# A change to a kernel

A Trainium2 kernel in raw Bass. Each change is traced through the code before it is run; then its result is given, and at the end why.

## The inputs

The reference program's inputs, by name, type and shape:

~~~text
x: float32 [64, 128, 256]
ctx_1024: float32 [64, 128, 256]
mask_BxS2_ik0: int32 [64, 128]
g_xattn: float32 [1]
g_ffn: float32 [1]
L0_xattn_Wq: float32 [256, 256]
L0_xattn_bq: float32 [256]
L0_xattn_Wk: float32 [256, 256]
L0_xattn_bk: float32 [256]
L0_xattn_Wv: float32 [256, 256]
L0_xattn_bv: float32 [256]
L0_ffn_Wg: float32 [8, 256]
L0_ffn_W1: float32 [8, 512, 256]
L0_ffn_W2: float32 [8, 256, 512]
L0_ffn_W3: float32 [8, 512, 256]
~~~

## The kernel

This version passes the check below. Parts that the changes do not touch are left out, as marked.

~~~python
from contextlib import ExitStack
import numpy as np
import concourse.bass as bass
from concourse import mybir
F32 = mybir.dt.float32
BF16 = mybir.dt.bfloat16
FP16 = mybir.dt.float16
F32R = mybir.dt.float32r
I32 = mybir.dt.int32
U32 = mybir.dt.uint32
ALU = mybir.AluOpType
ACT = mybir.ActivationFunctionType
AX_X = mybir.AxisListType.X
P = 128
D = 256
HEADS = 16
DH = 16
GB = 4
GT = GB * P
KD = D // P
VW = 32
# ... lines 22 to 24 left out
E = 8
F = 512
ROW = D + E
# ... lines 28 to 32 left out
A_K, B_K = SPLIT + 1, SPLIT + 3
# ... lines 34 to 36 left out
OT_AT = 2
R_AT, ST_AT = P, 2 * P
class Batch:
    def __init__(self, k, s, total):
        self.k, self.s, self.total = k + s // 8, s % 8, total
    def back(self, n):
        return Batch(self.k, self.s - n, self.total)
    @property
    def ok(self):
        return not isinstance(self.k, int) or 0 <= 8 * self.k + self.s < self.total
    def times(self, n, more=0):
        return self.k * (8 * n) + (self.s * n + more)
    def turn(self, ring, n, more=0):
        return self.k * (8 // ring * n) + (self.s // ring * n + more)
    @property
    def tok(self):
        return self.k * (8 * P) + self.s * P
    @property
    def j(self):
        return self.s % GB
    @property
    def group(self):
        return Group(self.k, self.s // GB, self.total // GB)
class Group:
    def __init__(self, k, p, total):
        self.k, self.p, self.total = k + p // 2, p % 2, total
    def on(self, n):
        return Group(self.k, self.p + n, self.total)
# ... lines 65 to 67 left out
    def times(self, n, more=0):
        return self.k * (2 * n) + (self.p * n + more)
    def turn(self, n, more=0):
# ... lines 71 to 77 left out
def wait(eng, sem, value):
    if not isinstance(value, int) or value > 0:
        eng.wait_ge(sem, value)
class Chain:
    def __init__(self, eng, sem, base=0, passed=None):
        self.eng, self.sem, self.base, self.n, self.passed = eng, sem, base, 0, passed
    def link(self, ins):
        ins.then_inc(self.sem, 1)
        self.n += 1
        self.eng.wait_ge(self.sem, self.base + self.n)
        if self.passed is not None and not isinstance(self.base, int):
            self.eng.sem_inc(self.passed, 1)
def attention(nc, ctx, w, x, ctx_t, mask, g_x, wq, bq, wk, bk, wv, bv, wg_t, out, rows, scores_t,
              mask_bias):
    n_tok = x.shape[0]
    NB = n_tok // P
    NG = NB // GB
# ... lines 95 to 98 left out
    def bank(name, dt=F32):
        return ctx.enter_context(nc.psum_tensor(name, [P, 512], dt))
    ident, passed = w["ident"], w["passed"]
# ... lines 102 to 107 left out
    mask_nat = sb("mask_nat", [NB, P], I32)
    bias_nat = sb("bias_nat", [NB, P], BF16)
    x_in = [sb(f"x_in{p}", [P, GB, D]) for p in range(2)]
    c_t = [sb(f"c_t{p}", [P, KD, GT]) for p in range(2)]
    mask_b = [sb(f"mask_b{p}", [P, GT], I32) for p in range(2)]
    stats1, mv1 = sb("stats1", [P, GB, 6]), sb("mv1", [P, GB, 2])
    v1, y1, t1, nm1 = sb("v1", [P, GB]), sb("y1", [P, GB]), sb("t1", [P, GB]), sb("nm1", [P, GB])
    xn, xn_t = sb("xn", [P, GB, D]), sb("xn_t", [P, KD, GT])
# ... lines 116 to 119 left out
    v_aug = [sb(f"v_aug{p}", [P, GB, HEADS, VW]) for p in range(2)]
# ... lines 121 to 125 left out
    x_res = [sb(f"x_res{p}", [P, GB, D]) for p in range(2)]
    x2 = [sb(f"x2_{p}", [P, GB, D]) for p in range(2)]
    stats2 = sb("stats2", [P, 6])
    mv2 = [sb(f"mv2_{p}", [P, GB, 2]) for p in range(2)]
    v2, y2, t2 = sb("v2", [P, GB]), sb("y2", [P, GB]), sb("t2", [P, GB])
    nm2 = sb("nm2", [P, GB])
    row = [sb(f"row{p}", [P, GB, ROW]) for p in range(2)]
    xn2_t = sb("xn2_t", [P, KD, GT])
    s_t = sb("s_t", [P, P])
    a_ps = [bank(f"a_ps{i}") for i in range(2)]
    b_ps = [bank(f"b_ps{i}") for i in range(2)]
    pv_ps = bank("pv_ps")
    f_ps = bank("f_ps")
    m_ps = bank("m_ps")
    o_ps = bank("o_ps")
    s_wq, s_wk, s_wv, s_misc = sem("s_wq"), sem("s_wk"), sem("s_wv"), sem("s_misc")
    s_ones, s_zero, s_rows1 = sem("s_ones"), sem("s_zero"), sem("s_rows1")
    s_bias, s_bias_st, s_gx = sem("s_bias"), sem("s_bias_st"), sem("s_gx")
    s_x = [sem(f"s_x{p}") for p in range(2)]
    s_c = [sem(f"s_c{p}") for p in range(2)]
    s_mv1, s_ln1, s_xn = sem("s_mv1"), sem("s_ln1"), sem("s_xn")
    s_st1 = sem("s_st1")
    f_done = sem("f_done")
    f_free = [sem(f"f_free{i}") for i in range(2)]
    q_hi, q_mid, q_lo = sem("q_hi"), sem("q_mid"), sem("q_lo")
    k_hi, k_r, k_mid, k_lo = sem("k_hi"), sem("k_r"), sem("k_mid"), sem("k_lo")
    s_q = [sem(f"s_q{p}") for p in range(2)]
    s_k = [sem(f"s_k{p}") for p in range(2)]
    a_done, max_done = sem("a_done"), sem("max_done")
    mt_done, nhi_done, nmid_done = sem("mt_done"), sem("nhi_done"), sem("nmid_done")
    s_m = [sem(f"s_m{i}") for i in range(2)]
    b_done, exp_done, pv_done, pv_out = sem("b_done"), sem("exp_done"), sem("pv_done"), sem("pv_out")
    ot_done, rd_done, ot_out, x2_done, st2_done, mv2_done, ln2 = (
        sem("ot_done"), sem("rd_done"), sem("ot_out"), sem("x2_done"), sem("st2_done"), sem("mv2_done"), sem("ln2"))
    xn2_done, xt2_done, xt2_out = sem("xn2_done"), sem("xt2_done"), sem("xt2_out")
    r_done, r_out, st_done, st_out = sem("r_done"), sem("r_out"), sem("st_done"), sem("st_out")
    s_res = [sem(f"s_res{p}") for p in range(2)]
    s_out = [sem(f"s_out{p}") for p in range(2)]
    s_row = [sem(f"s_row{p}") for p in range(2)]
    s_sc = sem("s_sc")
    def steps(eng, step):
        for g in range(4):
            for j in range(GB):
                step(eng, Batch(g // 2, 4 * (g % 2) + j, NB))
        with eng.Fori(2, NG // 2 - 1, 1) as k:
            for s in range(2 * GB):
                step(eng, Batch(k, s, NB))
        for g in range(NG - 2, NG + 4):
            for j in range(GB):
# ... lines 175 to 196 stand in the diff
            def load_const(dst, src, ready):
                sp.dma_start(dst, src).then_inc(ready, 16)
            def square(m):
                return m.rearrange("(k p) n -> p k n", p=P)
            def over_rows(v):
                return v.rearrange("(a n) -> a n", a=1).to_broadcast([P, v.shape[0]])
            def load_x(g):
                if g.ok:
                    wait(sp, s_xn, g.times(4, -4))
                    sp.sem_inc(passed, 1)
                    sp.dma_start(x_in[g.p][:], x[bass.ds(g.tok, GT), :].rearrange("(t p) d -> p t d", p=P)).then_inc(s_x[g.p], 16)
            def load_c(g):
                if g.ok:
                    wait(sp, f_done, g.times(8, -8))
                    sp.sem_inc(passed, 1)
                    wait(sp, f_free[1], g.times(4, -5))
                    sp.sem_inc(passed, 1)
                    sp.dma_start(c_t[g.p][:], ctx_t[:, bass.ds(g.tok, GT)].rearrange("(k p) t -> p k t", p=P)).then_inc(s_c[g.p], 16)
                    sp.dma_start(mask_b[g.p][:], mask.rearrange("b (a s) -> a (b s)", a=1)[:, bass.ds(g.tok, GT)].to_broadcast([P, GT])).then_inc(s_c[g.p], 16)
            def stacked(st, r):
                return st[r:SPLIT:len(Q_ROWS), :, :].rearrange("d (h k) t -> d h (k t)", k=KD)
            def flat(parts, part):
                return parts[:, part, :, :].rearrange("p k t -> p (k t)")
            def stack_q(g):
                if not g.ok:
                    return
                wait(sp, b_done, g.times(16, -16))
                for part, ready in ((HI, q_hi), (MID, q_mid), (LO, q_lo)):
                    sp.wait_ge(ready, g.times(2, 2))
                    for r, have in enumerate(Q_ROWS):
                        if have == part:
                            sp.dma_start(stacked(q_st[g.p], r), flat(q_part, part)).then_inc(s_q[g.p], 16)
            def stack_k(g):
                if not g.ok:
                    return
                wait(sp, b_done, g.times(16, -16))
                sp.sem_inc(passed, 1)
                sp.dma_start(k_st[g.p][MASK_ROW:MASK_ROW + 1, :, :],
                             mask_bias[0:1, bass.ds(g.tok, GT)].unsqueeze(1).to_broadcast([1, HEADS, GT])).then_inc(s_k[g.p], 16)
                for part, ready in ((HI, k_hi), (MID, k_mid), (LO, k_lo)):
                    sp.wait_ge(ready, g.times(2, 2))
                    for r, have in enumerate(K_ROWS):
                        if have == part:
                            sp.dma_start(stacked(k_st[g.p], r), flat(k_part, part)).then_inc(s_k[g.p], 16)
            def residual(g):
                if g.ok:
# ... lines 243 to 245 left out
            def max_rows(b):
                if b.ok:
                    sp.wait_ge(nmid_done, b.times(1, 1))
                    for i in range(2):
                        r = MAX_ROW + i
                        sp.dma_start(q_st[b.group.p][r:r + 1, :, b.j * P:(b.j + 1) * P], neg_m[b.s % 2][:, i, :]).then_inc(s_m[b.s % 2], 16)
            def store_x2(g):
                if g.ok:
                    sp.wait_ge(x2_done, g.times(4, 4))
                    sp.sem_inc(passed, 1)
                    sp.dma_start(out[bass.ds(g.tok, GT), :].rearrange("(t p) d -> p t d", p=P), x2[g.p][:]).then_inc(s_out[g.p], 16)
            def store_scores(g):
                if g.ok:
                    sp.wait_ge(r_out, g.times(1, 1))
                    sp.sem_inc(passed, 1)
                    sp.dma_start(scores_t[:, bass.ds(g.tile, P)], s_t[:]).then_inc(s_sc, 16)
            def store_rows(g):
                if g.ok:
                    sp.wait_ge(st_out, g.times(1, 1))
                    sp.sem_inc(passed, 1)
                    sp.dma_start(rows[bass.ds(g.tok, GT), :].rearrange("(t p) d -> p t d", p=P), row[g.p][:]).then_inc(s_row[g.p], 16)
            load_x(Group(0, 0, NG))
            load_const(wq_sb[:], square(wq), s_wq)
            load_const(bq_sb[:], bq, s_wq)
            load_c(Group(0, 0, NG))
            load_const(mask_nat[:], mask, s_misc)
            load_const(wk_sb[:], square(wk), s_wk)
            load_const(bk_sb[:], bk, s_wk)
            load_const(wv_sb[:], square(wv), s_wv)
            load_const(bv_sb[:], over_rows(bv), s_wv)
            load_x(Group(0, 1, NG))
            sp.wait_ge(s_ones, 1)
            for p in range(2):
                load_const(q_st[p][MASK_ROW:MASK_ROW + 1, :, :], ones_bf[:], s_rows1)
                for i in range(2):
                    load_const(k_st[p][MAX_ROW + i:MAX_ROW + i + 1, :, :], ones_bf[:], s_rows1)
            sp.wait_ge(s_bias, 1)
            sp.dma_start(mask_bias.rearrange("a (b s) -> (a b) s", s=P), bias_nat[:]).then_inc(s_bias_st, 16)
            sp.wait_ge(s_bias_st, 16)
            stack_q(Group(0, 0, NG))
            sp.wait_ge(s_zero, 3)
            load_const(wg_sb[:, :, 0:E], square(wg_t), s_misc)
            load_const(gx_raw[:], over_rows(g_x), s_misc)
            load_c(Group(0, 1, NG))
            stack_k(Group(0, 0, NG))
            def step(sp, b):
                g = b.group
                if b.j == 0:
                    residual(g)
                    load_x(g.on(2))
                    load_c(g.on(2))
# ... lines 297 to 305 stand in the diff
            steps(sp, step)
            for p in range(2):
                sp.wait_ge(s_out[p], 16 * (NG // 2))
                sp.wait_ge(s_row[p], 16 * (NG // 2))
            sp.wait_ge(s_sc, 16 * NG)
            sp.wait_ge(s_rows1, 16 * 6)
        @block.gpsimd
        def _(pool):
            for p in range(2):
                pool.memset(v_aug[p][:], 0.0).then_inc(s_zero, 1)
            pool.memset(wg_sb[:], 0.0).then_inc(s_zero, 1)
            pool.memset(ident[:], 0.0).then_inc(w["s_id"], 1)
            pool.wait_ge(w["s_id"], 1)
            pool.affine_select(out=ident[:], in_=ident[:], compare_op=ALU.not_equal, fill=1.0, base=0,
                               pattern=[[-1, P]], channel_multiplier=1).then_inc(w["s_id"], 1)
            def rsqrt(c, var, v, y, t):
                c.link(pool.tensor_scalar(v[:], var, EPS, None, ALU.add))
                c.link(pool.tensor_scalar(y[:].bitcast(I32), v[:].bitcast(I32), -0.5, MAGIC, ALU.mult, ALU.add))
                for _ in range(3):
                    c.link(pool.tensor_tensor(t[:], y[:], y[:], ALU.mult))
                    c.link(pool.tensor_tensor(t[:], t[:], v[:], ALU.mult))
                    c.link(pool.tensor_scalar(t[:], t[:], -0.5, 1.5, ALU.mult, ALU.add))
                    c.link(pool.tensor_tensor(y[:], y[:], t[:], ALU.mult))
            def scales(c, mv, v, y, t, nm):
                rsqrt(c, mv[:, :, 1], v, y, t)
                c.link(pool.tensor_tensor(t[:], mv[:, :, 0], y[:], ALU.mult))
                c.link(pool.tensor_scalar(nm[:], t[:], -1.0, None, ALU.mult))
                assert c.n == LN_OPS
            def ln1(g):
                if g.ok:
                    pool.wait_ge(s_mv1, g.times(4, 4))
                    wait(pool, s_xn, g.times(4))
                    pool.sem_inc(passed, 1)
                    scales(Chain(pool, s_ln1, g.times(LN_OPS), passed), mv1, v1, y1, t1, nm1)
            def ln2_scales(g):
                if g.ok:
                    pool.wait_ge(mv2_done, g.times(4, 4))
                    wait(pool, xn2_done, g.times(4))
                    pool.sem_inc(passed, 1)
                    scales(Chain(pool, ln2, g.times(LN_OPS), passed), mv2[g.p], v2, y2, t2, nm2)
            def split_q(g, m):
                if g.ok:
                    pool.wait_ge(q_mid, g.times(2, m + 1))
                    pool.tensor_tensor(q_part[:, LO, m, :], q_rest[:, m, :], q_part[:, MID, m, :], ALU.subtract).then_inc(q_lo, 1)
            def rest_k(g, m):
                if g.ok:
                    pool.wait_ge(k_hi, g.times(2, m + 1))
# ... lines 353 to 365 left out
            def step(pool, b):
                g = b.group
# ... lines 368 to 379 left out
        def _(act):
            def f_wait(g, u):
                act.wait_ge(f_done, g.times(8, u + 1))
            def xn_t_out(g, k):
                if g.ok:
                    f_wait(g, k)
                    act.activation(xn_t[:, k, :], f_bank(g, k)[:], ACT.Copy).then_inc(f_free[k], 1)
            def hi_q(g, m):
                if g.ok:
                    f_wait(g, 2 + m)
                    if m == 0:
                        last = g.on(-1)
                        wait(act, s_q[last.p], last.turn(Q_SENT, Q_SENT))
                    act.activation(q_part[:, HI, m, :], f_bank(g, m)[:], ACT.Identity, bias=bq_sb[:, m:m + 1]).then_inc(q_hi, 1)
            def mid_q(g, m):
                if g.ok:
                    act.wait_ge(f_free[m], g.times(4, 2))
                    act.activation(q_part[:, MID, m, :], q_rest[:, m, :], ACT.Copy).then_inc(q_mid, 1)
            def hi_k(g, m):
                if g.ok:
                    act.wait_ge(f_free[m], g.times(4, 3))
                    if m == 0:
                        last = g.on(-1)
                        wait(act, s_k[last.p], last.turn(K_SENT, K_SENT))
                    act.activation(k_part[:, HI, m, :], k_val[:, m, :], ACT.Copy).then_inc(k_hi, 1)
            def mid_k(g, m):
                if g.ok:
                    act.wait_ge(k_r, g.times(2, m + 1))
                    act.activation(k_part[:, MID, m, :], k_rest[:, m, :], ACT.Copy).then_inc(k_mid, 1)
            def normalise(g, ts):
                if g.ok:
                    act.wait_ge(s_ln1, g.times(LN_OPS, LN_OPS))
                    wait(act, f_done, g.times(8, -6))
                    act.wait_ge(s_x[g.p], g.turn(16, 16))
                    for t in ts:
                        act.activation(xn[:, t, :], x_in[g.p][:, t, :], ACT.Identity, bias=nm1[:, t:t + 1],
                                       scale=y1[:, t:t + 1]).then_inc(s_xn, 1)
            def exp(b, q):
                if b.ok:
                    act.wait_ge(b_done, b.times(4, q + 1))
                    if q == 0:
                        wait(act, pv_done, b.times(1, -1))
                    act.activation(p_t[b.s % 2][:, 4 * q:4 * q + 4, :], b_ps[q % 2][:].rearrange("p (h s) -> p h s", s=P),
                                   ACT.Exp, scale=SCALE).then_inc(exp_done, 1)
            def neg_hi(b):
                if b.ok:
                    act.wait_ge(mt_done, b.times(1, 1))
                    wait(act, s_m[b.s % 2], b.turn(2, 32))
                    act.activation(neg_m[b.s % 2][:, 0, :], m_ps[0:HEADS, 0:P], ACT.Copy, scale=-1.0).then_inc(nhi_done, 1)
            def pv_copy(b):
                if b.ok:
                    act.wait_ge(pv_done, b.times(1, 1))
                    wait(act, ot_done, b.times(1, -1))
                    act.activation(o_t[b.s % 2][:], pv_ps[:].rearrange("p (a s) -> p a s", s=P), ACT.Copy).then_inc(pv_out, 1)
            def normalise2(g, ts):
                if g.ok:
                    act.wait_ge(ln2, g.times(LN_OPS, LN_OPS))
                    wait(act, s_row[g.p], g.turn(16))
                    for t in ts:
                        act.activation(row[g.p][:, t, 0:D], x2[g.p][:, t, :], ACT.Identity, bias=nm2[:, t:t + 1],
                                       scale=y2[:, t:t + 1]).then_inc(xn2_done, 1)
            def xt2_copy(g, k):
# ... lines 442 to 448 stand in the diff
                    wait(act, s_sc, g.times(16))
                    wait(act, st_done, g.times(1))
                    act.activation(s_t[:], m_ps[:, R_AT:R_AT + P], ACT.Copy).then_inc(r_out, 1)
            act.wait_ge(s_wq, 32)
            g = Group(0, 0, NG)
            normalise(g, range(GB))
            for k in range(KD):
                xn_t_out(g, k)
            for m in range(KD):
                hi_q(g, m)
                mid_q(g, m)
            for m in range(KD):
                hi_k(g, m)
                mid_k(g, m)
            normalise(Group(0, 1, NG), range(GB))
            act.wait_ge(s_misc, 16 * 3)
            act.activation(gx[:], gx_raw[:], ACT.Tanh).then_inc(s_gx, 1)
            def step(act, b):
                g, f = b.group, b.group.on(1)
                exp(b.back(3), 3)
                if b.j == 0:
                    xn_t_out(f, 0)
                if b.j == 1:
                    hi_q(f, 0)
# ... lines 473 to 482 stand in the diff
                    normalise(g.on(2), (0, 1))
                exp(b.back(2), 0)
                exp(b.back(2), 1)
                if b.j == 1:
                    mid_q(f, 0)
                if b.j == 2:
                    mid_k(f, 0)
                if b.j == 0:
                    xn_t_out(f, 1)
                if b.j == 1:
# ... lines 493 to 505 stand in the diff
                if b.j == 2:
                    mid_k(f, 1)
            steps(act, step)
        @block.vector
        def _(dve):
            dve.memset(ones_bf[:], 1.0).then_inc(s_ones, 1)
            def stats(g, ts):
                if not g.ok:
                    return
                dve.wait_ge(s_x[g.p], g.turn(16, 16))
                wait(dve, s_ln1, g.times(LN_OPS))
                for t in ts:
                    dve.bn_stats(stats1[:, t, :], x_in[g.p][:, t, :]).then_inc(s_st1, 1)
                dve.wait_ge(s_st1, g.times(4, ts[-1] + 1))
                dve.sem_inc(passed, 1)
                for t in ts:
                    dve.bn_aggr(mv1[:, t, :], stats1[:, t, :]).then_inc(s_mv1, 1)
            def rest_q(g, m):
                if g.ok:
                    dve.wait_ge(q_hi, g.times(2, m + 1))
                    wait(dve, q_lo, g.times(2, m - 1))
                    dve.scalar_tensor_tensor(out=q_rest[:, m, :], in0=f_bank(g, m)[:], scalar=bq_sb[:, m:m + 1],
                                             in1=q_part[:, HI, m, :], op0=ALU.add, op1=ALU.subtract).then_inc(f_free[m], 1)
            def make_k(g, m):
                if g.ok:
                    dve.wait_ge(f_done, g.times(8, 5 + m))
                    dve.wait_ge(s_c[g.p], g.turn(32, 32))
                    wait(dve, k_r, g.times(2, m - 1))
                    dve.scalar_tensor_tensor(out=k_val[:, m, :], in0=f_bank(g, m)[:], scalar=bk_sb[:, m:m + 1],
                                             in1=mask_b[g.p][:], op0=ALU.add, op1=ALU.mult).then_inc(f_free[m], 1)
            def make_v(g, i):
                if g.ok:
                    dve.wait_ge(f_done, g.times(8, 7 + i))
                    if i == 0:
                        wait(dve, pv_done, g.times(4, -4))
                    for t in range(2):
                        ins = dve.tensor_tensor(v_aug[g.p][:, 2 * i + t, :, 0:DH],
                                                f_bank(g, i)[:, t * D:(t + 1) * D].rearrange("p (h d) -> p h d", d=DH),
                                                bv_sb[:].rearrange("p (h d) -> p h d", d=DH), ALU.add)
                    ins.then_inc(f_free[i], 1)
            def maximum(b, q):
                if b.ok:
                    dve.wait_ge(a_done, b.times(4, q + 1))
                    if q == 0:
                        wait(dve, mt_done, b.times(1, -1))
                    dve.tensor_reduce(m_sb[b.s % 2][:, 4 * q:4 * q + 4], a_ps[q % 2][:].rearrange("p (h s) -> p h s", s=P),
                                      AX_X, ALU.max).then_inc(max_done, 1)
            def row_scores(g):
                if g.ok:
                    dve.wait_ge(st_done, g.times(1, 1))
                    dve.tensor_copy(row[g.p][:, :, D:ROW],
# ... lines 557 to 562 left out
            def finish(b):
# ... lines 564 to 566 left out
                o = o_ps[:].rearrange("p (h v) -> p h v", v=VW)
                wait(dve, ot_out, b.times(1))
# ... lines 569 to 571 left out
                dve.tensor_tensor(o_n[:].rearrange("p (h d) -> p h d", d=DH), o[:, :, 0:DH],
                                  rden[:].unsqueeze(2).to_broadcast([P, HEADS, DH]), ALU.mult).then_inc(ot_out, 1)
                dve.wait_ge(ot_out, b.times(1, 1))
                g = b.group
                dve.wait_ge(s_res[g.p], g.turn(16, 16))
                if b.j == 0:
                    wait(dve, s_out[g.p], g.turn(16))
                    wait(dve, xn2_done, g.times(4, -4))
                dve.scalar_tensor_tensor(out=x2[g.p][:, b.j, :], in0=o_n[:], scalar=gx[:, 0:1], in1=x_res[g.p][:, b.j, :],
                                         op0=ALU.mult, op1=ALU.add).then_inc(x2_done, 1)
                dve.wait_ge(x2_done, b.times(1, 1))
                wait(dve, mv2_done, b.times(1))
                dve.bn_stats(stats2[:], x2[g.p][:, b.j, :]).then_inc(st2_done, 1)
                dve.wait_ge(st2_done, b.times(1, 1))
                wait(dve, ln2, g.times(LN_OPS, -LN_OPS))
                dve.sem_inc(passed, 1)
                dve.bn_aggr(mv2[g.p][:, b.j, :], stats2[:]).then_inc(mv2_done, 1)
            g = Group(0, 0, NG)
            stats(g, range(GB))
            dve.wait_ge(s_zero, 3)
            for p in range(2):
                dve.memset(v_aug[p][:, :, :, DH:DH + 1], 1.0).then_inc(s_zero, 1)
            dve.wait_ge(s_misc, 16)
            dve.tensor_scalar(bias_nat[:], mask_nat[:], -1.0, MASKED, ALU.add, ALU.mult).then_inc(s_bias, 1)
            dve.wait_ge(s_wq, 32)
            for m in range(KD):
                rest_q(g, m)
            dve.wait_ge(s_wk, 32)
            dve.wait_ge(s_wv, 32)
            for m in range(KD):
                make_k(g, m)
            for i in range(2):
                make_v(g, i)
            stats(Group(0, 1, NG), range(GB))
            dve.wait_ge(s_gx, 1)
            def step(dve, b):
                f = b.group.on(1)
                maximum(b, 0)
                if b.j == 1:
                    stats(b.group.on(2), range(GB))
                if b.j == 1:
                    rest_q(f, 0)
                if b.j == 2:
                    make_k(f, 0)
                if b.j == 3:
                    make_v(f, 0)
                neg_mid(b.back(1))
                maximum(b, 1)
                maximum(b, 2)
                finish(b.back(4))
                if b.j == 1:
                    rest_q(f, 1)
                if b.j == 2:
                    make_k(f, 1)
# ... lines 626 to 632 stand in the diff
        def _(pe):
            pe.wait_ge(w["s_id"], 2)
            def front(g, u):
                if not g.ok:
                    return
                i = u % 2
                ps = f_bank(g, i)
                if isinstance(g.k, int) and g.k + g.p == 0:
                    wait(pe, f_free[i], u // 2)
                elif u == 0:
                    wait(pe, f_free[0], g.times(4))
                    wait(pe, f_free[1], g.times(4))
                else:
                    pe.wait_ge(f_free[1 - i], g.times(4, (u - 1) // 2 + 1))
                if u < 2:
                    pe.wait_ge(s_xn, g.times(4, 4))
                    for t in range(GB):
                        mm = pe.transpose(ps[:, t * P:(t + 1) * P], xn[:, t, u * P:(u + 1) * P], ident[:])
                elif u < 6:
                    wt, src = (wq_sb, xn_t) if u < 4 else (wk_sb, c_t[g.p])
                    if isinstance(g.k, int):
                        pe.wait_ge(*((s_wq, 32) if u < 4 else (s_wk, 32)))
                    if u < 4:
                        pe.wait_ge(f_free[0], g.times(4, 1))
                        pe.wait_ge(f_free[1], g.times(4, 1))
                    else:
                        pe.wait_ge(s_c[g.p], g.turn(32, 32))
                    for k in range(KD):
                        mm = pe.matmul(ps[:], wt[:, k, i * P:(i + 1) * P], src[:, k, :], start=(k == 0), stop=(k == KD - 1))
                else:
                    if isinstance(g.k, int):
                        pe.wait_ge(s_wv, 32)
                    for t in range(2):
                        tok = (2 * (u - 6) + t) * P
                        for k in range(KD):
                            mm = pe.matmul(ps[:, t * D:(t + 1) * D], c_t[g.p][:, k, tok:tok + P], wv_sb[:, k, :],
                                           start=(k == 0), stop=(k == KD - 1))
                mm.then_inc(f_done, 1)
            def scores(b, q):
                if not b.ok:
                    return
                g = b.group
                if q == 0 and b.j == 0:
                    pe.wait_ge(s_q[g.p], g.turn(Q_SENT, Q_SENT))
                    pe.wait_ge(s_k[g.p], g.turn(K_SENT, K_SENT))
                wait(pe, max_done, b.times(4, q - 1))
                for i in range(4):
                    h, tok = 4 * q + i, slice(b.j * P, (b.j + 1) * P)
                    mm = pe.matmul(a_ps[q % 2][:, i * P:(i + 1) * P], q_st[g.p][0:A_K, h, tok], k_st[g.p][0:A_K, h, tok],
                                   start=True, stop=True)
                mm.then_inc(a_done, 1)
            def scores_t_(b, q):
                if not b.ok:
                    return
                g = b.group
                if q == 0:
                    pe.wait_ge(s_m[b.s % 2], b.turn(2, 32, 32))
                wait(pe, exp_done, b.times(4, q - 1))
                for i in range(4):
                    h, tok = 4 * q + i, slice(b.j * P, (b.j + 1) * P)
# ... lines 693 to 702 stand in the diff
                pe.wait_ge(exp_done, b.times(4, q + 1))
                for i in range(4):
                    h = 4 * q + i
                    mm = pe.matmul(pv_ps[VW * i:VW * (i + 1), q * P:(q + 1) * P], v_aug[b.group.p][:, b.j, h, :],
                                   p_t[b.s % 2][:, h, :], start=True, stop=True)
                if q == 3:
                    mm.then_inc(pv_done, 1)
            def m_free(b):
                use = Batch(b.k, b.s, NB).back(1)
                if use.ok:
                    pe.wait_ge(nmid_done, use.times(1, 1))
            def router(g, b):
                if g.ok:
                    pe.wait_ge(xt2_out, g.times(2, 2))
                    wait(pe, st_out, g.times(1))
                    m_free(b)
                    for k in range(KD):
                        for t in range(GB):
                            mm = pe.matmul(m_ps[VW * t:VW * (t + 1), R_AT:R_AT + P], wg_sb[:, k, :], xn2_t[:, k, t * P:(t + 1) * P],
                                           start=(k == 0), stop=(k == KD - 1))
                    mm.then_inc(r_done, 1)
            def scores_back(g, b):
                if g.ok:
                    pe.wait_ge(r_out, g.times(1, 1))
                    pe.sem_inc(passed, 1)
                    m_free(b)
                    pe.transpose(m_ps[:, ST_AT:ST_AT + P], s_t[:], ident[:]).then_inc(st_done, 1)
            def max_t(b):
                use, g = b.back(1), b.group.on(-3)
# ... lines 732 to 741 stand in the diff
                    pe.transpose(m_ps[0:HEADS, 0:P], m_sb[use.s % 2][:], ident[:]).then_inc(mt_done, 1)
# ... lines 743 to 759 stand in the diff
            pe.wait_ge(s_rows1, 16 * 6)
            pe.wait_ge(s_zero, 5)
            pe.wait_ge(s_misc, 16 * 3)
            def step(pe, b):
                g = b.group
                for q in range(4):
                    scores(b, q)
                    if q == OT_AT:
                        out_back(b)
# ... lines 769 to 787 stand in the diff
CUTS = 3
BIG = 1e30
SEARCH_CONSTS = 4 + CUTS + 4
SEL_CONSTS = SEARCH_CONSTS + 17
def select(nc, ctx, w, scores_t, sh):
    n_tok = scores_t.shape[1] * GB
    CAP = n_tok // E
    ST = CAP // P
    T = n_tok // P
    TP = 2 * T
    EP = E // 2
    def sb(name, shape, dt=F32):
        return ctx.enter_context(nc.sbuf_tensor(name, shape, dt))
    def sem(name):
        return ctx.enter_context(nc.semaphore(name))
    sc = sb("sc", [P, n_tok // CHUNKS])
    ts = sb("ts", [TP, EP, P])
    same, before, group = sb("same", [P, P]), sb("before", [TP, TP]), sb("group", [TP, TP])
    slot = sb("slot", [P, CAP])
    slot_of = sb("slot_of", [P, ST])
    ones_row, ones = sb("ones_row", [1, P]), sb("ones", [TP, P])
    part_max, part_min = sb("part_max", [P, 1]), sb("part_min", [P, 1])
    ends, spread = sb("ends", [1, 2, E]), sb("spread", [1, 2, P])
    junk = sb("junk", [P, CUTS, n_tok // CHUNKS], BF16)
    cut = [sb(f"cut{p}", [P, CUTS + 1]) for p in range(2)]
    ge = [sb(f"ge{p}", [P, CUTS + 1]) for p in range(2)]
    step = [sb(f"step{p}", [P, 1]) for p in range(2)]
    nth, cnt, passes = sb("nth", [P, CUTS]), sb("cnt", [P, CUTS]), sb("passes", [P, 1])
    high, lo_hi = sb("high", [P, CUTS + 1]), sb("lo_hi", [P, 2])
    parity, pair, by_pair = sb("parity", [P, 2, T]), sb("pair", [P, EP]), sb("by_pair", [P, EP, 2])
    top = sb("top", [1, E])
    th = sb("th", [TP, EP, 2])
    above, tied, place = sb("above", [TP, EP, P]), sb("tied", [TP, EP, P]), sb("place", [TP, EP, P])
    n_above, left = sb("n_above", [TP, EP]), sb("left", [TP, EP])
    chosen, count = sb("chosen", [TP, EP, P]), sb("count", [TP, EP, P])
    start, end = sb("start", [TP, EP]), sb("end", [TP, EP])
    upto = sb("upto", [TP, EP, P + 1], FP16)
    tile_no = sb("tile_no", [TP, 1])
    under = [t[:].rearrange("p a s -> p (a s)").bitcast(FP16)[:, 0:CAP] for t in (above, tied, place)]
    hot = sb("hot", [TP, EP, CAP], FP16)
    cnt_junk = [sb(f"cnt_junk{i}", [P, P]) for i in range(2)]
    pos = sb("pos", [P, E * ST])
    tot_ps, small_ps, g_ps = sh["banks"][0], sh["banks"][1], sh["banks"][2:6]
    idx_all, neg_top, s_pos = sh["idx_all"], sh["neg_top"], sh["s_pos"]
    s_sc, s_ts, s_e = sem("s_sc2"), sem("s_ts"), sem("s_e2")
    s_pm, s_bound = sem("s_pm"), sem("s_bound")
    s_top_t, s_top, s_top_b = sem("s_top_t"), sem("s_top"), sem("s_top_b")
# ... lines 835 to 839 left out
    def sync(sp):
# ... lines 841 to 843 left out
        for b in range(2):
            for t in range(GB):
                sp.dma_start(ts[b * T + t:(b + 1) * T:GB, :, :], by_tile[b, t, :, 0:EP, :]).then_inc(s_ts, 16)
    def gpsimd(pool):
# ... lines 848 to 862 left out
        c.link(pool.memset(group[:], 1.0))
        c.link(pool.affine_select(out=group[:, 0:T], in_=group[:, 0:T], compare_op=ALU.is_ge, fill=0.0,
                                  base=T - 1, pattern=[[0, T]], channel_multiplier=-1))
        c.link(pool.affine_select(out=group[:, T:TP], in_=group[:, T:TP], compare_op=ALU.is_ge, fill=0.0,
                                  base=-T, pattern=[[0, T]], channel_multiplier=1))
        c.link(pool.affine_select(out=before[:], in_=group[:], compare_op=ALU.is_ge, fill=0.0, base=-1,
# ... lines 869 to 884 left out
    def vector(dve):
# ... lines 886 to 951 left out
        dve.wait_ge(s_ts, 16 * 2 * GB)
# ... lines 953 to 992 left out
    def tensor(pe):
        pe.wait_ge(s_e, SEARCH_CONSTS)
        pe.wait_ge(s_pm, 2)
        for i, part in enumerate((part_max, part_min)):
            mm = pe.transpose(small_ps[0:1, i * P:(i + 1) * P], part[:], w["ident"][:])
        mm.then_inc(s_top_t, 1)
        pe.wait_ge(s_top, 2)
        pe.matmul(small_ps[:, 0:E], ones_row[:], top[:], start=True, stop=True)
        for i in range(2):
            mm = pe.matmul(small_ps[:, E + i:E + i + 1], spread[:, i, :], ones_row[:, 0:1], start=True, stop=True)
        mm.then_inc(s_top_b, 1)
# ... lines 1004 to 1011 left out
        pe.matmul(small_ps[0:TP, 0:EP], group[:], n_above[:], start=True, stop=False)
# ... lines 1013 to 1025 left out
def experts(nc, ctx, w, rows, g_f, w1_t, w3_t, w2_t, out, sh):
# ... lines 1027 to 1029 left out
    SPAN = CAP // HT
    TT = SPAN // P
# ... lines 1032 to 1073 left out
    class Expert:
        def __init__(self, k, p):
            self.k, self.p = k + p // 2, p % 2
        def on(self, n):
            return Expert(self.k, self.p + n)
# ... lines 1079 to 1081 left out
        def times(self, n, more=0):
            return self.k * (2 * n) + (self.p * n + more)
        def turn(self, n, more=0):
            return self.k * n + more
    def weights_split(eng, e, n):
        if e.ok:
            if isinstance(e.k, int) and e.k == 0 and e.p == 0:
                eng.wait_ge(w_lo_first, n)
            else:
                eng.wait_ge(w_lo_done, e.times(3, n - 3))
    def over(eng, step):
        for p in range(2):
            step(Expert(0, p))
        with eng.Fori(1, E // 2 - 1, 1) as k:
# ... lines 1096 to 1148 left out
    def scalar(act):
# ... lines 1150 to 1160 left out
        def product_hi(e, n):
# ... lines 1162 to 1164 left out
            act.activation(hid_hi[n // FT][:, n % FT, :], act_h[n % 4][:], ACT.Copy).then_inc(hid_hi_done, 1)
        def y_copy(e, st):
# ... lines 1167 to 1169 left out
            act.activation(y[st][:], y_ps[st % 2][:, 0:D], ACT.Copy, scale=weight[e.p][:, st:st + 1]).then_inc(y_out, 1)
        def weights_hi(e, i):
            if e.ok:
                act.wait_ge(s_w[e.p], e.turn(48, 48))
# ... lines 1174 to 1177 left out
                act.activation(w_hi[e.p][i][:], (w1, w3, w2)[i][e.p][:], ACT.Copy).then_inc(w_hi_done, 1)
        def tokens_hi(e, i):
            if e.ok:
# ... lines 1181 to 1183 left out
                act.activation(x_hi[e.p][:, k, h * SPAN:(h + 1) * SPAN], t_ps[i % 2][:, 0:SPAN], ACT.Copy).then_inc(x_hi_done, 1)
# ... lines 1185 to 1203 left out
    def vector(dve):
# ... lines 1205 to 1208 left out
        def list_of(e):
            if e.ok:
                wait(dve, s_xg[e.p], e.turn(16 * ST))
# ... lines 1212 to 1218 left out
        def raw(e):
            if e.ok:
                i = e.times(1)
                dve.wait_ge(s_xg[e.p], e.turn(16 * ST, 16 * ST))
# ... lines 1223 to 1281 left out
    def tensor(pe):
        pe.wait_ge(s_one, 1)
        pe.wait_ge(s_pos, E * ST)
        def transposes(e, i):
            if e.ok:
                k, h = i % KD, i // KD
                if i == 0:
                    pe.wait_ge(s_xg[e.p], e.turn(16 * ST, 16 * ST))
                wait(pe, t_out, e.times(TRANS, i - 1))
                for t in range(TT):
                    mm = pe.transpose(t_ps[i % 2][:, t * P:(t + 1) * P], xg[e.p][:, h * TT + t, k * P:(k + 1) * P], w["ident"][:])
                mm.then_inc(t_done, 1)
# ... lines 1294 to 1298 left out
        def products(ps, e, i, f, h):
            passes = [(w_, x_, k) for k in range(KD) for w_, x_ in ((w_hi, x_hi), (w_hi, x_lo), (w_lo, x_hi))]
            for n, (w_, x_, k) in enumerate(passes):
                mm = pe.matmul(ps[:, 0:SPAN], w_[e.p][i][:, k, f], x_[e.p][:, k, h * SPAN:(h + 1) * SPAN],
                               start=(n == 0), stop=(n == len(passes) - 1))
            return mm
# ... lines 1305 to 1313 left out
        def down(e, st):
# ... lines 1315 to 1321 left out
            for n, (h_, w_, f) in enumerate(passes):
                mm = pe.matmul(y_ps[st % 2][:, 0:D], h_[h][:, f, t], w_[e.p][2][:, f, :], start=(n == 0), stop=(n == len(passes) - 1))
            mm.then_inc(y_done, 1)
# ... lines 1325 to 1338 left out
def build(nc, x, ctx_t, mask, g_x, g_f, wq, bq, wk, bk, wv, bv, wg_t, w1_t, w3_t, w2_t, out):
    n_tok = x.shape[0]
    rows = nc.dram_tensor("rows_scratch", (n_tok, ROW), F32, kind="Internal").ap()
    scores_t = nc.dram_tensor("scores_scratch", (P, n_tok // GB), F32, kind="Internal").ap()
    mask_bias = nc.dram_tensor("mask_scratch", (1, n_tok), BF16, kind="Internal").ap()
    with ExitStack() as whole:
        w = {"ident": whole.enter_context(nc.sbuf_tensor("ident", [P, P], F32)),
             "s_id": whole.enter_context(nc.semaphore("s_id")),
             "passed": whole.enter_context(nc.semaphore("passed"))}
# ... lines 1348 to 1351 left out
def choose_and_run(nc, ctx, w, rows, scores_t, g_f, w1_t, w3_t, w2_t, out):
# ... lines 1353 to 1363 left out
    with nc.Block() as block:
        @block.sync
        def _(sp):
# ... lines 1367 to 1369 left out
        def _(pool):
# ... lines 1371 to 1373 left out
        def _(act):
            run["scalar"](act)
        @block.vector
        def _(dve):
# ... lines 1378 to 1380 left out
        def _(pe):
# ... lines 1382 to 1422 left out
~~~

## The check

Each version is built for the chip and then run in the instruction-level simulator with its race detector on. The run must end, and the outputs must be finite and agree with the reference within bounds. A version can fail by a data race, a semaphore race, a deadlock, NaN or inf, wrong values, a read of memory that it has not written, or a refusal by the build. The simulator fills memory that was never written with NaN and refuses most reads of bytes that still belong to an earlier tile. The race detector takes semaphore waits and drains, with what follows from them, as order. Queue order serves between TensorE's matmuls and transposes, except in the row-tile case below; on another engine it does not order a compute instruction's write after an earlier compute instruction's read, whatever the distance. It also counts as data races, when nothing orders them, two engines on one PSUM bank and 32-partition quadrant, reads included; two matmuls from different row tiles of one tiling mode into one bank and quadrant; and two Pool instructions in which different Q7 cores both read or both write the same 16 partitions, the cores being counted from each operand's start partition. A wait on an engine's compute instruction covers its earlier compute instructions. Most reads of SBUF or PSUM bytes last written under another tensor's name are refused, padding included.

## Change 1, to the kernel above

~~~diff
--- before.py
+++ after.py
@@ -175,22 +175,6 @@
                 step(eng, Batch(g // 2, 4 * (g % 2) + j, NB))
     def f_bank(g, i):
         return m_ps if i == 1 and isinstance(g.k, int) and g.k == 0 and g.p == 0 else f_ps
-    O_USES = sorted([((j, OT_AT), "ot", j) for j in range(GB)]
-                    + [((3, 0), "xt", 0), ((0, 0), "xt", 1)])
-    O_LAG = {("xt", 0): 2, ("xt", 1): 3}
-    def o_free(eng, g, q, j):
-        at = [x[0] for x in O_USES].index((j, q))
-        for back in range(1, 4 * len(O_USES)):
-            i, turn = (at - back) % len(O_USES), (at - back) // len(O_USES)
-            (_, what, n) = O_USES[i]
-            if what == "ot":
-                use = Batch(g.k, 4 * g.p + n + 4 * turn, NB).back(4)
-                if use.ok:
-                    return wait(eng, ot_out, use.times(1, 1))
-            else:
-                use = g.on(turn - O_LAG[what, n])
-                if use.ok:
-                    return wait(eng, xt2_out, use.times(2, n + 1))
     with nc.Block() as block:
         @block.sync
         def _(sp):
@@ -297,9 +281,9 @@
                 if b.j == 1:
                     store_x2(g.on(-2))
                 if b.j == 2:
-                    store_scores(g.on(-3))
                     stack_q(g.on(1))
                 if b.j == 3:
+                    store_scores(g.on(-3))
                     store_rows(g.on(-3))
                     stack_k(g.on(1))
                 max_rows(b.back(1))
@@ -442,7 +426,7 @@
                 if g.ok:
                     act.wait_ge(xt2_done, g.times(2, k + 1))
                     wait(act, r_done, g.times(1))
-                    act.activation(xn2_t[:, k, :], o_ps[:], ACT.Copy).then_inc(xt2_out, 1)
+                    act.activation(xn2_t[:, k, :], pv_ps[:], ACT.Copy).then_inc(xt2_out, 1)
             def router_out(g):
                 if g.ok:
                     act.wait_ge(r_done, g.times(1, 1))
@@ -473,10 +457,8 @@
                 if b.j == 2:
                     hi_k(f, 0)
                 neg_hi(b.back(1))
-                if b.j == 0:
-                    xt2_copy(g.on(-3), 1)
-                if b.j == 3:
-                    xt2_copy(g.on(-2), 0)
+                if b.j < 2:
+                    xt2_copy(g.on(-3), b.j)
                 if b.j == 2:
                     normalise2(g.on(-2), (0, 1))
                 if b.j == 3:
@@ -493,13 +475,13 @@
                     hi_q(f, 1)
                 if b.j == 2:
                     hi_k(f, 1)
-                if b.j == 2:
+                if b.j == 3:
                     normalise2(g.on(-2), (2, 3))
                 if b.j == 3:
                     normalise(g.on(2), (2, 3))
                 exp(b.back(2), 2)
                 pv_copy(b.back(3))
-                if b.j == 0:
+                if b.j == 1:
                     router_out(g.on(-3))
                 if b.j == 1:
                     mid_q(f, 1)
@@ -626,7 +608,7 @@
                 if b.j == 3:
                     make_v(f, 1)
                 maximum(b, 3)
-                if b.j == 1:
+                if b.j == 2:
                     row_scores(b.group.on(-3))
             steps(dve, step)
         @block.tensor
@@ -693,10 +675,12 @@
                     mm = pe.matmul(b_ps[q % 2][:, i * P:(i + 1) * P], k_st[g.p][0:B_K, h, tok], q_st[g.p][0:B_K, h, tok],
                                    start=True, stop=True)
                 mm.then_inc(b_done, 1)
-            def values(b, q):
+            def values(b, q, back):
                 if not b.ok:
                     return
                 if q == 0:
+                    if b.j in (1, 2) and back.ok:
+                        pe.wait_ge(xt2_out, back.times(2, b.j))
                     pe.wait_ge(f_free[1], b.group.times(4, 4))
                     pe.wait_ge(f_free[0], b.group.times(4, 4))
                     wait(pe, pv_out, b.times(1))
@@ -732,10 +716,10 @@
                 if use.ok:
                     if isinstance(use.k, int) and use.k + use.s == 0:
                         pe.wait_ge(f_free[1], 4)
-                    if b.j == 1 and g.ok:
+                    if b.j == 2 and g.ok:
                         pe.wait_ge(r_out, g.times(1, 1))
                         pe.sem_inc(passed, 1)
-                    if b.j == 2 and g.ok:
+                    if b.j == 3 and g.ok:
                         pe.wait_ge(st_out, g.times(1, 1))
                     wait(pe, nmid_done, use.times(1))
                     pe.wait_ge(max_done, use.times(4, 4))
@@ -743,17 +727,19 @@
             def out_back(b):
                 use = b.back(4)
                 if use.ok:
-                    o_free(pe, b.group, OT_AT, b.j)
+                    wait(pe, ot_out, use.times(1))
                     pe.wait_ge(pv_out, use.times(1, 1))
                     for a in range(4):
                         mm = pe.transpose(o_ps[:, a * P:(a + 1) * P], o_t[use.s % 2][:, a, :], ident[:])
                     mm.then_inc(ot_done, 1)
-            def xn2_back(g, k, at):
-                if g.ok:
-                    o_free(pe, *at)
+            def xn2_back(g, k, b):
+                if g.ok:
+                    last = b.back(4)
+                    if last.ok:
+                        pe.wait_ge(pv_out, last.times(1, 1))
                     pe.wait_ge(xn2_done, g.times(4, 4))
                     for t in range(GB):
-                        mm = pe.transpose(o_ps[:, t * P:(t + 1) * P], row[g.p][:, t, k * P:(k + 1) * P], ident[:])
+                        mm = pe.transpose(pv_ps[:, t * P:(t + 1) * P], row[g.p][:, t, k * P:(k + 1) * P], ident[:])
                     mm.then_inc(xt2_done, 1)
             for u in range(8):
                 front(Group(0, 0, NG), u)
@@ -769,19 +755,17 @@
                     scores_t_(*((b.back(2), q - 1) if q else (b.back(3), 3)))
                     if q == 2:
                         for i in range(4):
-                            values(b.back(3), i)
-                        if b.j == 0:
+                            values(b.back(3), i, g.on(-3))
+                        if b.j == 1:
                             router(g.on(-3), b)
-                        if b.j == 1:
+                        if b.j == 2:
                             scores_back(g.on(-3), b)
                     if q in (0, 2):
                         front(g.on(1), 2 * b.j + q // 2)
                     if q == 0:
                         max_t(b)
-                    if (b.j, q) == (3, 0):
-                        xn2_back(g.on(-2), 0, (g, q, b.j))
-                    if (b.j, q) == (0, 0):
-                        xn2_back(g.on(-3), 1, (g, q, b.j))
+                    if q == 0 and b.j < 2:
+                        xn2_back(g.on(-3), b.j, b)
             steps(pe, step)
 CHUNKS = P // E
 ROUNDS = 14
~~~

### Trace

1. Hunks in order.
 - `O_USES`, `O_LAG`, `o_free` go. They computed waits on `ot_out` and `xt2_out` before each PE write of `o_ps`.
 - SP: `store_scores(g.on(-3))` moves from j=2 to j=3 (`s_t`, `r_out`, `s_sc`).
 - ACT `xt2_copy`: the source changes from `o_ps` to `pv_ps`.
 - ACT step: `xt2_copy(g.on(-3), b.j)` at j=0 and j=1, replacing k=0 at j=3 of the previous group and k=1 at j=0.
 - ACT: `normalise2` (2,3) moves from j=2 to j=3, and `router_out` from j=0 to j=1.
 - DVE: `row_scores` moves from j=1 to j=2.
 - PE `values`: new argument `back`; it may wait on `xt2_out`.
 - PE `max_t`: the `r_out` and `st_out` waits move to j=2 and j=3.
 - PE `out_back`: waits `ot_out` at `use.times(1)`. `xn2_back` writes `pv_ps`, waiting on `pv_out` of `b.back(4)`.
 - PE step: router at j=1, scores_back at j=2, xn2_back at q=0 for j=0 and j=1.

2. `o_ps` after the removal. Its remaining writer is `out_back`, its reader is `finish`. For use n, `wait(pe, ot_out, use.times(1))` asks for n counts, so batch n-1 has been finished. `finish` increments `ot_out` on the `o_n` multiply that reads `o`; a wait covers the earlier reads of the same engine. The bank has one user pair now, so this wait suffices.

3. Main loop on `pv_ps`, group G, middle trip. PE at step j=0, q=0 runs `xn2_back(G-3, 0, b)`. The last writer is `values` of batch 4G-4, issued in step 4G-1. `last = b.back(4)` is 4G-4, and `pv_out >= 4G-3` orders its `pv_copy` before the transposes. At q=2 of that step, `values(b.back(3), ...)` has batch 4G-3, whose j is 1, so `pe.wait_ge(xt2_out, back.times(2, b.j))` asks for 2(G-3)+1: the copy of k=0 is done. At step j=1, q=0, last is 4G-3; its `pv_out` follows its `values`, which followed the copy. Then `values` of batch 4G-2 has j=2 and waits for 2(G-3)+2. Both directions are ordered while batches are valid.

4. Does that wait deadlock? ACT step j=0 does `exp(b.back(3), 3)`, `xn_t_out(f, 0)`, `neg_hi`, then `xt2_copy`. `exp` 3 needs `scores_t_(b.back(3), 3)`, issued at q=0 before `xn2_back`; `neg_hi` needs `max_t`, also before it. `front` for u=0 is issued at q=0 ahead of them too. `wait(act, r_done, g.times(1))` concerns the previous group's router. Every dependency is earlier on PE, so nothing is circular there.

5. `normalise2` at j=2 and j=3 of group G makes `xn2_done` complete for group G-2 before `xn2_back` of that group in group G+1 at j=0. `finish` at j=0 of group G waits `xn2_done` to 4(G-2), reached at step j=3 of group G-1. Consistent.

6. `m_ps`, late groups. The router now sits at j=1, with `m_free(b)` waiting `nmid_done` for `b.back(1)`. At b=4NG+1, `b.back(1)` is 4NG, not valid, so that wait vanishes. Does the read of batch 4NG-1's maxima stay ordered? At q=1 of this step `scores_t_(b.back(2), 0)` is batch 4NG-1 and waits `s_m`; the DMA behind it was issued after SP's `wait_ge(nmid_done, ...)`. The router comes later at q=2. Ordered. `max_t` at j=2 waits `r_out`, at j=3 `st_out`, matching the new places. `scores_back` itself waits `r_out`, the next router `st_out`.

7. SP: `store_scores` at j=3 waits `r_out`, which ACT's `router_out` at j=1 provides; `store_rows` waits `st_out`, which DVE provides at j=2. `s_t` is rewritten only after `wait(act, s_sc, g.times(16))` and `st_done`. No trouble.

8. The tail for `pv_ps`. Steps run up to group NG+3. Take G = NG+1, whose `g.on(-3)` is NG-2, a real group. Step b = 4(NG+1): `last` = 4NG is not valid, so no `pv_out` wait is made. Is the last `pv_copy` (batch 4NG-1) ordered before k=0? PE's own `out_back` at step 4NG+3 has use 4NG-1 and waited `pv_out >= 4NG`. Yes, that part holds.

9. Next question in the same tail: what separates k=0's reader from k=1's writer? In the main loop it was the wait inside `values` and the `pv_out` that followed. At b=4NG+4, q=2, `values(b.back(3), i, g.on(-3))` has batch 4NG+1. Its first lines are `if not b.ok: return`, so the `xt2_out` wait below it is never reached. The rest of PE's step j=0 after `xn2_back`: `scores` invalid, `out_back` with use 4NG invalid, `scores_t_` of 4NG+2 invalid, router only at j=1, `front` for group NG+2 invalid. PE executes no wait.

10. Step b=4NG+5, q=0: `scores_t_` and `max_t` are invalid (use 4NG+4). `xn2_back(NG-2, 1, b)`: `last` is 4NG+1, invalid, no wait; `pe.wait_ge(xn2_done, g.times(4, 4))` asks for 4(NG-1), the same value k=0 already passed. The four transposes then write `pv_ps[:, 0:512]`. ACT meanwhile runs `xt2_copy(NG-2, 0)`, waiting `xt2_done >= 2(NG-2)+1` and reading all of `pv_ps`. No semaphore from that ACT read reaches PE before the k=1 write: the first is the router's `xt2_out` wait at q=2, later in the queue. ACT's read and PE's write share the bank and all four quadrants.

11. Does something indirect order it? `xn2_done` at 4(NG-1) comes from ACT's step 4NG+3, before the `xt2_copy` of step 4NG+4, so it does not cover it. The removed `o_free` looked back through earlier uses and would have found an `xt2_out` wait; the new code has no counterpart when `last` is invalid. G = NG+2 (group NG-1) repeats the gap. The Trainium skill's PSUM page says a TensorE write and a ScalarE access on one bank and quadrant raise a collision, with wrong data read; semaphores must separate them.

12. Weighing. The steady loop, `o_ps`, `m_ps` and the stores hold. The tail gap is unconditional: in the last two groups PE writes k=1 over `pv_ps` with nothing ordering ACT's read of k=0. Wrong values could follow for those tokens, but the race detector should report the access pair first. The forecast is a data race on `pv_ps`.

Verdict before the run: it fails with a data race (chance of passing: 4 in 100).

### Result

The version failed with a data race.

~~~text
PsumBankConflict: PSUM bank conflict (core 0): Activation READ(pv_ps) and the earlier PE WRITE(pv_ps) both use PSUM bank 4, partitions 0-31, and nothing orders them: the earlier instruction is PE instruction #4022 and engine Activation is only synchronized with PE instructions through #4018.
Prior Instruction I-7041 :  PE Matmult out=[dt.float32@pv_ps_set+384:[[512, 128], [1, 128]]] in=[dt.float32@ident_set:[[128, 128], [1, 128]], dt.float32@row0_set+920:[[1056, 128], [1, 128]]] start_tensor_calc=True stop_tensor_calc=True is_transpose=True tile_size=(128, 128) tile_position=(0, 0)  update:S[xt2_done]++1
Current Instruction I-2583 : ACT Activation wait:S[r_done]>=14 out=[dt.float32@xn2_t_set:[[1024, 128], [1, 512]]] in=[dt.float32@pv_ps_set:[[512, 128], [1, 512]], 0, 1, 0] func=ActivationFunctionType.Copy  update:S[xt2_out]++1
~~~

## Trying a fix

Steps 9 and 10 already found this fault. Offset `+384` of `pv_ps`, read from `row0_set+920`, is the last k=1 transpose, #4022, and ACT is synchronized only through #4018. ACT's `r_done` wait for 14 marks group 14. The invalid-`last` case needs an `xt2_out` wait before the transposes.

~~~diff
--- before.py
+++ after.py
@@ -738,4 +738,6 @@
                     if last.ok:
                         pe.wait_ge(pv_out, last.times(1, 1))
+                    else:
+                        wait(pe, xt2_out, g.times(2, k))
                     pe.wait_ge(xn2_done, g.times(4, 4))
                     for t in range(GB):
~~~

In both tail groups the k=1 transposes now wait for `xt2_out` at 2g+1, which only the k=0 copy supplies. The k=0 wait for 2g is met by the preceding group. ACT's copy needs only earlier PE work, so no cycle appears, and the next increment of `xt2_out` follows the wait. Steady steps stay unchanged. The remaining risk is a second fault in the moved `m_ps` work or in left-out lines. Chance of passing: 90 in 100.

The patched version passed the check.

The pass confirms that the added `xt2_out` wait cures the fault; the patched version was not run on a chip. For k=0 the wait adds no order: `values` and then the router already asked for the same counts. For k=1, in the last two groups, PE gives up writing while ACT copies k=0, an overlap one bank cannot allow. No other printed place had to be mended to pass the check.

## Why change 1 failed

The check counts two engines on one PSUM bank and 32-partition quadrant, with nothing ordering them, as a race. In the kernel before the change these transposes used `o_ps`, and the search in `o_free` passed over invalid uses to an earlier valid one.

A chip could give wrong results too: the Trainium skill's PSUM page gives `PSUM_COLLISION` and wrong data for such an overlap (not run).

The trace in hindsight. Steps 9 and 10 decided it.

Step 11 is partly false: the removed `o_free` "would have found an `xt2_out` wait". For k=1 at G=NG+1 it first meets the `ot_out` use of batch 4NG-1, still valid, and returns that wait; the `xt2_out` wait was made earlier, by that batch's `out_back`. Only at G=NG+2 does k=1's own call return `xt2_out`.

Steps 2, 6 and 7 lean on left-out parts of `finish`, `neg_mid` and `row_scores`. The patched version's pass settles those doubts for the check only. The repeat at G=NG+2 is not in the message, but the same added wait covers it.

To carry over. When work is moved into a PSUM bank and relies on another user's waits, run the drain steps by hand: a wait inside a helper that returns on an invalid batch vanishes there while the other writer is still active.
